# A change to a kernel

A Trainium2 kernel in raw Bass. Each change is traced through the code before it is run; then its result is given, and at the end why.

## The inputs

From the reference program:

~~~python
kernel_name = 'mk_flamingo_gated_d1_seqx_r8_3669c9'
~~~

The reference program's inputs, by name, type and shape:

~~~text
x: float32 [32, 128, 128]
ctx_1024: float32 [32, 120, 128]
mask_SxS2_ik0: int32 [128, 120]
g_xattn: float32 [1]
g_ffn: float32 [1]
L0_xattn_Wq: float32 [128, 128]
L0_xattn_bq: float32 [128]
L0_xattn_Wk: float32 [128, 128]
L0_xattn_bk: float32 [128]
L0_xattn_Wv: float32 [128, 128]
L0_xattn_bv: float32 [128]
L0_xattn_Wo: float32 [128, 128]
L0_xattn_bo: float32 [128]
L0_ffn_gate_w: float32 [128, 8]
L0_ffn_gate_b: float32 [8]
L0_ffn_w1: float32 [8, 128, 512]
L0_ffn_b1: float32 [8, 512]
L0_ffn_w2: float32 [8, 512, 128]
L0_ffn_b2: float32 [8, 128]
~~~

## The kernel

This version passes the check below. Parts that the changes do not touch are left out, as marked.

~~~python
from contextlib import ExitStack
import concourse.bass as bass
from concourse import mybir
F32 = mybir.dt.float32
F32R = mybir.dt.float32r
I32 = mybir.dt.int32
U32 = mybir.dt.uint32
ALU = mybir.AluOpType
ACT = mybir.ActivationFunctionType
AX_X = mybir.AxisListType.X
B, LQ, D = 32, 128, 128
LK = 120
NH, DK = 16, 8
NE, FF = 8, 512
NC = FF // 128
GB = 4
NG = B // GB
HG = 4
NHG = NH // HG
NP = GB * NHG
TOK = GB * LQ
KEYS = GB * LK
EPS = 1e-5
MASKED = -1e30
NR = GB * NG + 6
EXTRAS = {0: (("V", 0), ("C", 1)), 1: (("K", 1), ("PROJ", -1)),
          2: (("Z", 1), ("Q", 1)), 3: (("Z2", -1), ("GATE", -1))}
FIRST = ("C", "K", "Z", "Q", "V")
SB = (5, 1, 2)
NB = len(SB)
SB0 = [sum(SB[:b]) for b in range(NB)]
LAST = [SB0[b] + SB[b] for b in range(NB)]
TS = 256
TH = TS // 128
FULL = [(2 * n * TOK - NE * (TS - 1)) // TS for n in LAST[:-1]]
HS = 128
SINGLES = NE + 1
PAIRED = ((2 * NG * TOK + NE * (HS - 1)) // HS - SINGLES + 1) // 2
NTB = [n - b for n, b in zip(FULL + [PAIRED], [0] + FULL)] + [SINGLES]
UNIT = [TS] * NB + [HS]
NPH = len(NTB)
NTM = max(NTB)
CAP = NG * TOK
NJ = CAP // TS
ROWS = NE * CAP + NE * TS
W_B1 = FF + NC * D
W_B2 = W_B1 + NC
WROW = W_B2 + D
NW = 6
NZ = 6
ROUTE_1, ROUTE = 4, 17
R_COUNT = 10
R_POS = 13
NTAB = 12
ZW, Z_TOK, Z_EXP = D + 4, D, D + 1
NYO = 10
NDP = NYO + 6
TRASH = 2 + NDP * TS
UB = GB // 2
NU = B // UB
NYG = 6
NPT = 8
ZROW = 8 * ZW
NIT = 48
LEAD = TH + 1
OPENING = ((-2, (0, 1)), (-1, (2,)))
CA = NC // TH
PAIRS = 4
DRAIN_PAIRS = {32: 4, 33: 3, 34: 4, 35: 3, 36: 3, 37: 2}
NEVER = 10 ** 6
def tile_order():
    pairs = NTB[NB - 1]
    run = -(-pairs // ((SINGLES + 1) // 2))
    order, single = [(b, i) for b in range(NB - 1) for i in range(NTB[b])], 0
    for i in range(pairs):
        order.append((NB - 1, i))
        if i % run == run - 1:
            two = range(single, min(single + 2, SINGLES))
            order += [(NB, c) for c in two]
            single += len(two)
    return order + [(NB, c) for c in range(single, SINGLES)]
TILES = tile_order()
NT = len(TILES)
def halves(n):
    return UNIT[TILES[n][0]] // HS
HALF = [(n, r) for n in range(NT) for r in range(halves(n))]
NH2 = len(HALF)
HALF0 = [HALF.index((n, 0)) for n in range(NT)] + [NH2]
SUBS = 2 * (NH2 + TH)
def round_plan():
    subs, k, j = {}, B, 0
    while j < SUBS and k < NR:
        n = 2 * DRAIN_PAIRS.get(k, PAIRS)
        subs[k] = list(range(j, min(j + n, SUBS)))
        j, k = j + n, k + 1
    return subs
PLAN = round_plan()
OPEN = B - 1
ROUND_OF = {j: k for k, js in PLAN.items() for j in js}
PLANNED = len(ROUND_OF)
BEHIND = {1 + n: key for n, key in enumerate([(0, 4)] + [(1, part) for part in range(5)])}
BEHIND.update({PLANNED // 2 + n: key for n, key in enumerate([(2, part) for part in range(5)] + [(3, part) for part in range(4)])})
FIRST_SUB = min(PLAN, default=B)
LAST_U = min(NHG * (FIRST_SUB - 1) + 1, NHG * B - 1)
STEPS = [o[0] for o in OPENING] + list(range(SUBS // 2))
STEP = {i: m for m, i in enumerate(STEPS)}
def rows_in(i):
    if i < 0:
        return dict(OPENING)[i]
    return (i + LEAD,) if i + LEAD < NH2 else ()
def rows_out(i):
    return i - TH if i >= TH else None
def chunks(i):
    n, r = HALF[i]
    each = NC // halves(n)
    return range(r * each, (r + 1) * each)
ZT_THROUGH = [sum(1 for i in STEPS[:m + 1] if rows_in(i)) for m in range(len(STEPS))]
YO_THROUGH = [sum(1 for i in STEPS[:m + 1] if rows_out(i) is not None) for m in range(len(STEPS))]
H_THROUGH = [sum(len(chunks(i)) for i in range(a + 1)) for a in range(NH2)]
STEP_OF_ROWS = {q: m for m, i in enumerate(STEPS) for q in rows_in(i)}
def late_u(a):
    return a % 2 == 0
def in_u(n):
    return n % 2 == 1 and n <= LAST_U
def prior_t(n):
    return max([m for m in range(max(n - 3, 0), n) if in_u(m) == in_u(n)], default=-1)
def entries_of(k):
    G, p = divmod(k, GB)
    found = []
    for one in EXTRAS[p]:
        F = G + one[1] if one else -1
        if one and (0 < F if one[0] in FIRST else 0 <= F) and F < NG:
            found.append((one[0], F))
        else:
            found.append(None)
    if p == 1 and not found[0] and 0 <= G - 2 < NG:
        found[0] = ("RANK", G - 2)
    return found
def riding(F):
    return ("RANK", F) not in ENTRY
def entry_order():
    order = [(name, 0) for name in FIRST]
    for k in range(NR):
        order += [key for key in entries_of(k) if key]
    return {key: n for n, key in enumerate(order)}
ENTRY = entry_order()
def rank_with(k):
    G, p = divmod(k + 1, GB)
    return G - 2 if p == 1 and 0 <= G - 2 < NG and riding(G - 2) else None
def at(group, per_group, k):
    return group * per_group + k
def wait(eng, sem, value):
    if value > 0:
        eng.wait_ge(sem, value)
def build(nc, x, ctx, mask, g_x, g_f, wq, bq, wk, bk, wv, bv, wo, bo, gate_w, gate_b, w1, b1, w2, b2,
          ident, sel, iota, hmask, out):
    with ExitStack() as es:
        def sb(name, shape, dt=F32):
            return es.enter_context(nc.sbuf_tensor(name, shape, dt))
        def ps(name):
            return es.enter_context(nc.psum_tensor(name, [128, 512], F32))
        def sem(name):
            return es.enter_context(nc.semaphore(name))
        zs = nc.dram_tensor("zs", [ROWS, ZW], F32, kind="Internal").ap()
        res = nc.dram_tensor("res", [TRASH + 2 * B * LQ, D], F32, kind="Internal").ap()
        wpk = nc.dram_tensor("wpk", [NE, 128, WROW], F32, kind="Internal").ap()
        b2d = nc.dram_tensor("b2d", [NE, D], F32, kind="Internal").ap()
        X = sb("X", [128, B, D])
        ctx_sb = sb("ctx_sb", [LK, B, D])
        I = sb("I", [128, 128])
        I_r = sb("I_r", [128, 128], F32R)
        iota_sb = sb("iota_sb", [128, NE])
        it_i = sb("it_i", [128, NIT], I32)
        it = sb("it", [128, NIT])
        tok_i = sb("tok_i", [128, B], I32)
        tokf = sb("tokf", [128, B])
        tri_i = sb("tri_i", [128, 128], I32)
        tri = sb("tri", [128, 128], F32R)
        zero = sb("zero", [128, ZROW])
        one_f = sb("one_f", [128, 128])
        jt = sb("jt", [128, NJ])
        odd8 = sb("odd8", [128, NE])
        ones = sb("ones", [128, 128], F32R)
        ebase = sb("ebase", [128, NE])
        upto = sb("upto", [128, NE, NE])
        hm = sb("hm", [128, HG])
        mbias = sb("mbias", [128, LK])
        mb_r = sb("mb_r", [128, LK], F32R)
        mask_i = sb("mask_i", [128, LK], I32)
        mtmp = sb("mtmp", [128, 4])
        gx = sb("gx", [128, 1])
        gf = sb("gf", [128, 1])
        tx = sb("tx", [128, 1])
        tf = sb("tf", [128, 1])
        wq_sb = sb("wq_sb", [128, NHG, 32])
        wk_sb = sb("wk_sb", [128, NHG, 32])
        bq_raw = sb("bq_raw", [128, NHG])
        bk_raw = sb("bk_raw", [128, NHG])
        bqn = sb("bqn", [128, 1])
        bkn = sb("bkn", [128, 1])
        wv_sb = sb("wv_sb", [128, D])
        bv_sb = sb("bv_sb", [128, 1])
        bvb = sb("bvb", [128, 128])
        wo_sb = sb("wo_sb", [128, D])
        bo_sb = sb("bo_sb", [128, D])
        wg_sb = sb("wg_sb", [128, NE])
        bg_sb = sb("bg_sb", [128, NE])
        b2_sb = sb("b2_sb", [128, NE])
        b2t = sb("b2t", [NE, D])
        eps4 = sb("eps4", [128, GB])
        mhalf4 = sb("mhalf4", [128, GB])
        stat1 = sb("stat1", [128, GB, 6])
        mv1 = sb("mv1", [128, NG, GB, 2])
        rstd1 = sb("rstd1", [128, NG, 2, GB])
        stat2 = sb("stat2", [128, GB, 6])
        mv2 = sb("mv2", [128, GB, 2])
        rstd2 = sb("rstd2", [128, 2, GB])
        z1 = sb("z1", [128, GB, D])
        z2 = sb("z2", [128, 2, GB, ZW])
        z1T = sb("z1T", [128, TOK])
        cT = sb("cT", [128, KEYS])
        Q = sb("Q", [128, 2, TOK])
        Kb = sb("Kb", [128, 2, HG, KEYS])
        Kt = sb("Kt", [128, KEYS])
        Vm = sb("Vm", [LK, 2, GB * HG, NHG * (32 + DK)])
        oneV = sb("oneV", [LK, NHG, 32])
        nmax = sb("nmax", [128, 4, HG])
        P = sb("P", [128, 4, HG, LK])
        PT = sb("PT", [LK, NPT, HG * LQ])
        orec = sb("orec", [128, LQ])
        OT = sb("OT", [128, 2, TOK])
        xb = sb("xb", [128, GB, D])
        z2T = sb("z2T", [128, TOK])
        gs = sb("gs", [128, GB, NE])
        tot = sb("tot", [128, NE])
        top = sb("top", [128, GB, 8])
        idx = sb("idx", [128, GB, 8], U32)
        idxf = sb("idxf", [128, GB, 2])
        diff = sb("diff", [128, GB])
        ediff = sb("ediff", [128, GB])
        esum = sb("esum", [128, GB])
        prec = sb("prec", [128, GB])
        pw = sb("pw", [128, NG, 2, GB])
        hot = sb("hot", [128, NG, 2, GB, NE])
        Mh = sb("Mh", [128, GB, NE], F32R)
        CU = sb("CU", [128, B + 1, NE], F32R)
        pe8 = sb("pe8", [128, GB, NE])
        pm = sb("pm", [128, 2, GB, NE])
        posf = sb("posf", [128, NG, 2, GB])
        posu = sb("posu", [128, NG, 2, GB], U32)
        tcmp = sb("tcmp", [128, NE, NJ])
        nt8 = sb("nt8", [128, NE])
        all8 = sb("all8", [128, NE])
        g8 = sb("g8", [128, NE])
        st8 = sb("st8", [128, NE])
        left8 = sb("left8", [128, NE])
        used = sb("used", [128, NE + 1])
        first = sb("first", [128, NPH])
        tend = sb("tend", [128, NE, NE])
        end8 = sb("end8", [128, NE])
        icmp = sb("icmp", [128, NTM, NE])
        imul = sb("imul", [128, NTM, NE])
        exf = sb("exf", [128, NPH, NTM])
        stf = sb("stf", [128, NTM])
        rowa = sb("rowa", [128, NTM])
        rowt = sb("rowt", [128, NTM])
        tab = sb("tab", [128, NPH, 2, NTM], I32)
        wbuf = sb("wbuf", [128, NW, WROW])
        zin = sb("zin", [128, NZ, TH, ZW])
        zT = sb("zT", [128, 2, TS])
        H = sb("H", [128, 2, NC, TS])
        yo = sb("yo", [128, NYO, TH, D])
        dpos = sb("dpos", [128, NDP, TH], U32)
        dsum = sb("dsum", [128, NDP, TH])
        own_i = sb("own_i", [128, NDP * TH], I32)
        own = sb("own", [128, NDP, TH])
        yg = sb("yg", [128, NYG, UB, 2, D])
        spare = sb("spare", [128, 1])
# ... lines 279 to 344 left out
        N_FIRST = 16 * 5
        N_CONST = 16 * 9
        N_WPK = 16 * (NE + 3)
        X_PARTS = ((GB, 2 * GB), (2 * GB, B))
        C_PARTS = ((0, GB), (GB, 2 * GB), (2 * GB, B))
        def group_x(G):
            return X[:, G * GB:(G + 1) * GB, :]
        def batch_x(G, i):
            return X[:, G * GB + i, :]
        def bank(*key):
            return Sb[ENTRY[key]] if ENTRY[key] < NHG else Eb
        def ranked(eng, F):
            if riding(F):
                eng.wait_ge(rank_read, sum(1 for f in range(F + 1) if riding(f)))
            else:
                freed(eng, "RANK", F)
        def ready(eng, *key):
            eng.wait_ge(e_ready, ENTRY[key] + 1)
        def freed(eng, *key):
            eng.wait_ge(e_free, ENTRY[key] + 1)
        def copied(eng, n):
            if n >= 0 and n % NHG >= 2:
                eng.wait_ge(pt_act, 2 * (n // NHG) + n % NHG - 1)
            elif n >= 0:
                eng.wait_ge(pt_dve, 2 * (n // NHG) + n % NHG + 1)
        def t_bank(n):
            return Ub if in_u(n) else Tb
        def u_bank(a):
            return Tb if late_u(a) else Ub
        def y_bank(m):
            return Sb[m % 2]
        def sent(r, n):
            return 16 * sum(halves(m) for m in range(r, n, NYO))
        def stored(eng):
            for r in range(NYO):
                wait(eng, y_out[r], sent(r, NT))
        def table_ready(eng, ph):
            eng.wait_ge(table_step, NTAB * (ph + 1))
        def zt_part(q):
            return zT[:, q // 2 % 2, q % 2 * HS:q % 2 * HS + HS]
        def h_part(q):
            return slice(q % 2 * HS, q % 2 * HS + HS)
        def unit_x(u):
            return X[:, u * UB:(u + 1) * UB, :]
        @block.sync
        def _(sp):
# ... lines 391 to 421 left out
            def load_w(n):
                ph, i = TILES[n]
                wait(sp, yo_done, HALF0[max(n - NW + 1, 0)])
                if i == 0:
                    table_ready(sp, ph)
                e = sp.value_load(tab[0:1, ph, 1, i:i + 1], min_val=0, max_val=NE - 1)
                sp.dma_start(wbuf[:, n % NW, :], wpk[bass.ds(e, 1)].squeeze(0)).then_inc(w_in[n % NW], 16)
            def load_z(n):
                ph, i = TILES[n]
                if i == 0:
                    table_ready(sp, ph)
                    for q in range(2):
                        sp.wait_ge(scat[q], 16 * 2 * GB * ((LAST[min(ph, NB - 1)] + 1 - q) // 2))
                if n >= NZ:
                    sp.wait_ge(zt_done, ZT_THROUGH[STEP_OF_ROWS[HALF0[n - NZ + 1] - 1]])
                row = sp.value_load(tab[0:1, ph, 0, i:i + 1], min_val=0, max_val=ROWS - UNIT[ph])
                sp.dma_start(zin[:, n % NZ, 0:halves(n), :], zs[bass.ds(row, UNIT[ph])].rearrange("(h p) d -> p h d", p=128)
                             ).then_inc(z_in[n % NZ], 16)
            def load_results(u):
                if u >= NYG:
                    sp.wait_ge(comb_done, u - NYG + 1)
                sp.dma_start(yg[:, u % NYG, :, :, :].rearrange("p i k d -> p (i k) d"),
                             res[TRASH:].rearrange("(p c) d -> p c d", p=LQ)[:, 2 * UB * u:2 * UB * (u + 1), :]
                             ).then_inc(yg_in[u % NYG], 16)
            def result(u):
                sp.wait_ge(comb_done, u + 1)
                sp.dma_start(out[u * UB:(u + 1) * UB].rearrange("b q d -> q b d"), unit_x(u)).then_inc(out_done, 16)
            sp.wait_ge(wpk_done, N_WPK)
            w_next = z_next = 0
            for n in range(NT):
                ahead = FULL[-1] if ROUND_OF.get(2 * HALF0[n + 1] - 1, NEVER) <= GB * (NG + 1) + 1 else NT
                while z_next < min(n + NZ, ahead) or w_next < min(n + NW, ahead):
                    if z_next < min(n + NZ, ahead):
# ... lines 455 to 468 left out
        def _(pe):
            mm = nc.tensor.matmul
            def entry(*key):
                if ENTRY[key] >= len(FIRST):
                    pe.wait_ge(e_free, ENTRY[key])
                return bank(*key)
            def z_entry(G):
                a = entry("Z", G)
                pe.wait_ge(z1_done, G + 1)
                for i in range(GB):
                    last = nc.tensor.transpose(a[:, i * LQ:(i + 1) * LQ], z1[:, i, :], I[:])
                last.then_inc(e_ready, 1)
            def c_entry(G):
                a = entry("C", G)
                pe.wait_ge(in_ctx[min(G, 2)], 16)
                for i in range(GB):
                    last = nc.tensor.transpose(a[:, i * LK:(i + 1) * LK], ctx_sb[:, G * GB + i, :], I[0:LK, 0:LK])
                last.then_inc(e_ready, 1)
            def k_entry(G):
                a = entry("K", G)
                freed(pe, "C", G)
                mm(a[:, 0:KEYS], wk_sb[:].rearrange("p g r -> p (g r)"), cT[:], start=True, stop=True).then_inc(e_ready, 1)
            def q_entry(G):
                a = entry("Q", G)
                freed(pe, "Z", G)
                mm(a[:], wq_sb[:].rearrange("p g r -> p (g r)"), z1T[:], start=True, stop=True).then_inc(e_ready, 1)
            def v_entry(G):
                a = entry("V", G)
                freed(pe, "C", G)
                for i in range(GB):
                    last = mm(a[0:LK, i * D:(i + 1) * D], cT[:, i * LK:(i + 1) * LK], wv_sb[:], start=True, stop=True)
                last.then_inc(e_ready, 1)
            def add_mask(n):
                if n < NHG:
                    freed(pe, FIRST[n], 0)
                else:
                    pe.wait_ge(s_free, n - NHG + 1)
                mm(Sb[n % NHG][:, 0:HG * LK].rearrange("p (j k) -> p j k", j=HG), I_r[:],
                   mb_r[:].unsqueeze(1).broadcast_to((128, HG, LK)), start=True, stop=False)
            def scores(k):
                G, i = divmod(k, GB)
                if i == 0:
                    freed(pe, "Q", G)
                    pe.wait_ge(kb_done, G + 1)
                    pe.wait_ge(kb_first, 1)
                for g in range(NHG):
                    r = slice(32 * g, 32 * g + 32)
                    mm(Sb[g][:, 0:HG * LK].rearrange("p (j k) -> p j k", j=HG), Q[r, G % 2, i * LQ:(i + 1) * LQ],
                       Kb[r, G % 2, :, i * LK:(i + 1) * LK], start=False, stop=True,
                       tile_position=(32 * g, 0)).then_inc(s_ready, 1)
            def transposes(n):
                pe.wait_ge(s_free, n + 1)
                copied(pe, prior_t(n))
                for j in range(HG):
                    last = nc.tensor.transpose(t_bank(n)[0:LK, j * LQ:(j + 1) * LQ], P[:, n % 4, j, :], I[:])
                last.then_inc(t_ready, 1)
            def values(k):
                G, i = divmod(k, GB)
                copied(pe, NHG * k + 1)
                copied(pe, NHG * k + NHG - 1)
                if i == 0:
                    freed(pe, "V", G)
                pe.wait_ge(o_free, k + 1)
                for g in range(NHG):
                    for j in range(HG):
                        mm(Ob[32 * j:32 * j + 32, 0:LQ], Vm[:, G % 2, i * HG + j, 32 * g:32 * g + 32],
                           PT[:, (NHG * k + g) % NPT, j * LQ:(j + 1) * LQ],
                           start=(g == 0), stop=(g == NHG - 1), tile_position=(0, 32 * j))
            def sums(k):
                for g in range(NHG):
                    for j in range(HG):
                        last = mm(Ob[32 * j:32 * j + 32, LQ:2 * LQ], oneV[:, g, :],
                                  PT[:, (NHG * k + g) % NPT, j * LQ:(j + 1) * LQ],
                                  start=(g == 0), stop=(g == NHG - 1), tile_position=(0, 32 * j))
                F = rank_with(k)
                if F is not None:
                    last = ranks(F, Ob[:, 2 * LQ:512])
                last.then_inc(pv_done, 1)
            def proj_entry(G):
                a = entry("PROJ", G)
                pe.wait_ge(o_free, at(G, GB, GB) + 1)
                for i in range(GB):
                    last = mm(a[:, i * D:(i + 1) * D], OT[:, G % 2, i * LQ:(i + 1) * LQ], wo_sb[:], start=True, stop=True)
                last.then_inc(e_ready, 1)
            def z2_entry(F):
                a = entry("Z2", F)
                pe.wait_ge(z2_done, F + 1)
                for i in range(GB):
                    last = nc.tensor.transpose(a[:, i * LQ:(i + 1) * LQ], z2[:, F % 2, i, 0:D], I[:])
                last.then_inc(e_ready, 1)
            def gate_entry(F):
                a = entry("GATE", F)
                freed(pe, "Z2", F)
                for i in range(GB):
                    last = mm(a[:, i * NE:(i + 1) * NE], z2T[:, i * LQ:(i + 1) * LQ], wg_sb[:], start=True, stop=True)
                last.then_inc(e_ready, 1)
            def ranks(F, a):
                c0 = F * GB
                pe.wait_ge(route_step, at(F, ROUTE, R_COUNT))
                mm(a[:, 0:GB * NE], tri[:], Mh[:].rearrange("p i e -> p (i e)"), start=True, stop=False)
                last = mm(a[:, 0:GB * NE], ones[:], CU[:, c0:c0 + GB, :].rearrange("p i e -> p (i e)"), start=False,
                          stop=True)
                if F + 1 in LAST:
                    last = mm(a[:, GB * NE:(GB + 1) * NE], ones[:], CU[:, c0 + GB, :], start=True, stop=True)
                return last
            def rank_entry(F):
                a = entry("RANK", F)
                ranks(F, a).then_inc(e_ready, 1)
            entries = {"Z": z_entry, "C": c_entry, "K": k_entry, "Q": q_entry, "V": v_entry, "PROJ": proj_entry,
                       "Z2": z2_entry, "GATE": gate_entry, "RANK": rank_entry}
            def first_product(a):
# ... lines 580 to 582 left out
                if a >= 2:
                    pe.wait_ge(h_done, H_THROUGH[a - 2])
                elif late_u(a):
                    copied(pe, NHG * B - 1)
                else:
# ... lines 588 to 615 left out
            def pair(keys):
                for j in keys:
                    i, q = divmod(j, 2)
                    if q == 1:
                        y_step(i)
                    elif i < NH2:
                        first_product(i)
            def round_(k):
# ... lines 624 to 649 left out
            c_entry(0)
            pe.wait_ge(in_first, N_FIRST)
            k_entry(0)
            z_entry(0)
            pe.wait_ge(prep_dve, 5)
            add_mask(0)
            add_mask(1)
            q_entry(0)
            add_mask(2)
            add_mask(3)
            scores(0)
            pe.wait_ge(in_wv, 16)
            v_entry(0)
            pe.wait_ge(in_const, N_CONST)
            nc.tensor.transpose(Ob[0:NE, D:2 * D], b2_sb[:], I[:]).then_inc(b2p_ready, 1)
            for k in range(NR):
                round_(k)
            pair(range(PLANNED, SUBS))
        @block.scalar
        def _(act):
            def exps(n):
                act.wait_ge(max_done, n + 1)
                wait(act, t_ready, n - 3)
                a = Sb[n % NHG]
                for j in range(HG):
                    ins = nc.scalar.activation(P[:, n % 4, j, :], a[:, j * LK:(j + 1) * LK], ACT.Exp,
                                               bias=nmax[:, n % 4, j:j + 1])
                ins.then_inc(s_free, 1)
            def copy_pt(n):
                act.wait_ge(t_ready, n + 1)
                wait(act, pv_done, n // NHG - 1)
                nc.scalar.copy(PT[:, n % NPT, :], t_bank(n)[0:LK, :]).then_inc(pt_act, 1)
            def evict(name, G):
                key = (name, G)
                a = bank(*key)
                if name == "Z":
                    ready(act, *key)
                    nc.scalar.copy(z1T[:], a[:]).then_inc(e_free, 1)
                elif name == "V":
                    ready(act, *key)
                    if G == 0:
                        act.wait_ge(const_done, 3)
                    nc.scalar.copy(Vm[:, G % 2, :, :].rearrange("p b (g c) -> p (b g) c", g=NHG)[:, :, 0:DK],
                                   a[0:LK, :].rearrange("p (h d) -> p h d", d=DK)).then_inc(e_free, 1)
                elif name == "C":
                    ready(act, *key)
                    nc.scalar.copy(cT[:], a[:, 0:KEYS]).then_inc(e_free, 1)
                elif name == "K":
                    ready(act, *key)
                    wait(act, kb_done, G)
                    nc.scalar.activation(Kt[:], a[:, 0:KEYS], ACT.Identity, bias=bkn[:, 0:1]).then_inc(e_free, 1)
                elif name == "Z2":
                    ready(act, *key)
                    nc.scalar.copy(z2T[:], a[:]).then_inc(e_free, 1)
                elif name == "Q":
                    ready(act, *key)
                    nc.scalar.activation(Q[:, G % 2, :], a[:], ACT.Identity, bias=bqn[:, 0:1]).then_inc(e_free, 1)
            def hidden(a):
                n = HALF[a][0]
                act.wait_ge(u_ready, a + 1)
                q = (HALF0[n + 1] - 1 if halves(n) == TH else a) - 2 * TH
                if q >= 0:
                    act.wait_ge(y_ready, STEP[q + TH] + 1)
                w = halves(n) * HS
                for c, h in enumerate(chunks(a)):
                    half = H[:, a // 2 % 2, h, :] if halves(n) == TH else H[:, a // 2 % 2, h, h_part(a)]
                    nc.scalar.activation(half, u_bank(a)[:, c * w:(c + 1) * w], ACT.Relu,
                                         bias=wbuf[:, n % NW, W_B1 + h:W_B1 + h + 1]).then_inc(h_done, 1)
            def pair(keys):
                for j in keys:
                    if j % 2 == 0 and j // 2 < NH2:
                        hidden(j // 2)
            def round_(k):
                ks = PLAN.get(k, [])
                G, p = divmod(k, GB)
                first, second = entries_of(k)
                if k < B:
                    exps(NHG * k)
                pair(ks[0:1])
                if k < B:
                    exps(NHG * k + 1)
                if first:
                    evict(*first)
                if k == 0:
                    evict("V", 0)
                    act.wait_ge(in_const, N_CONST)
                    nc.scalar.activation(tx[:], gx[:], ACT.Tanh).then_inc(tanh_done, 1)
                    nc.scalar.activation(tf[:], gf[:], ACT.Tanh).then_inc(tanh_done, 1)
                    act.wait_ge(b2p_ready, 1)
                    nc.scalar.copy(b2t[:], Ob[0:NE, D:2 * D]).then_inc(b2t_done, 1)
                if k < B:
                    exps(NHG * k + 2)
                pair(ks[2:3])
                if k < B:
                    exps(NHG * k + 3)
                if second:
                    evict(*second)
                pair(ks[4:5])
                if k < B:
                    copy_pt(NHG * k + 2)
                    copy_pt(NHG * k + 3)
                pair(ks[6:7])
                if p == 0 and 0 <= G - 2 < NG:
                    act.wait_ge(route_step, at(G - 2, ROUTE, ROUTE_1))
                    nc.scalar.activation(ediff[:], diff[:], ACT.Exp).then_inc(ediff_done, 1)
            evict("C", 0)
            act.wait_ge(prep_dve, 3)
            evict("K", 0)
            evict("Z", 0)
            evict("Q", 0)
            for k in range(NR):
                round_(k)
            pair(range(PLANNED, SUBS))
            for u in range(NU):
                act.wait_ge(yg_in[u % NYG], 16 * (u // NYG + 1))
                for i in range(u * UB, (u + 1) * UB):
                    G, r = divmod(i, GB)
                    second = yg[:, u % NYG, i % UB, 1, :]
                    ins = nc.scalar.activation(second, second, ACT.Copy, scale=pw[:, G, 1, r:r + 1])
                ins.then_inc(weighed, 1)
        @block.gpsimd
        def _(pool):
            def rstd(mv, r, done, G):
                nc.gpsimd.tensor_tensor(r[:, 0, :], mv[:, :, 1], eps4[:], ALU.add).then_inc(done, 1)
                pool.wait_ge(done, at(G, 2, 1))
                nc.gpsimd.tensor_tensor(r[:, 1, :], r[:, 0, :], mhalf4[:], ALU.pow).then_inc(done, 1)
            def normalise(dst, G, mv, r, done, r_done, batches=range(GB)):
                pool.wait_ge(r_done, at(G, 2, 2))
                for i in batches:
                    ins = nc.gpsimd.tensor_scalar(dst[:, i, :], batch_x(G, i), mv[:, i, 0:1], r[:, 1, i:i + 1],
                                                  ALU.subtract, ALU.mult)
                if batches[-1] == GB - 1:
                    ins.then_inc(done, 1)
            def masked_keys(G, heads):
                if heads[0] == 0:
                    freed(pool, "K", G)
                    if G >= 2:
                        pool.wait_ge(s_ready, NP * (G - 1))
                for j in heads:
                    ins = nc.gpsimd.tensor_scalar(Kb[:, G % 2, j, :], Kt[:], hm[:, j:j + 1], None, ALU.mult)
                if heads[-1] == HG - 1:
                    ins.then_inc(kb_done, 1)
            def residual_base(G):
                if G >= 1:
                    freed(pool, "PROJ", G - 1)
                nc.gpsimd.tensor_tensor(xb[:], group_x(G), bo_sb[:].unsqueeze(1).broadcast_to((128, GB, D)),
                                        ALU.add).then_inc(xb_done, 1)
            def behind_sums(k):
                if 1 <= k <= B:
                    pool.wait_ge(pv_done, k)
            def scatter(F, part, parts):
                if part == 0:
                    if F == 0:
                        pool.wait_ge(zs_clear, 16)
                    pool.wait_ge(z2_done, F + 1)
                    pool.wait_ge(route_step, at(F, ROUTE, R_POS))
                for i in range(GB):
                    for k in range(2):
                        if (2 * i + k) * parts // (2 * GB) != part:
                            continue
                        nc.gpsimd.indirect_dma_start(
                            out=zs, out_offset=bass.IndirectOffsetOnAxis(ap=posu[:, F, k, i:i + 1], axis=0),
                            in_=z2[:, F % 2, i, :], in_offset=None).then_inc(scat[F % 2], 16)
            def scatter_out(i):
                q = rows_out(i)
                if q is None:
                    return
                n, h = HALF[q]
                pool.wait_ge(yo_done, q + 1)
                nc.gpsimd.indirect_dma_start(
                    out=res, out_offset=bass.IndirectOffsetOnAxis(ap=dpos[:, n % NDP, h:h + 1], axis=0),
                    in_=yo[:, n % NYO, h, :], in_offset=None).then_inc(y_out[n % NYO], 16)
            def half(F, n):
                if 0 <= F < NG - 1:
                    scatter(F, n, 2 * GB)
            def queries(G, batches):
                if 2 <= G < NG:
                    normalise(z1, G, mv1[:, G], rstd1[:, G], z1_done, rstd1_done, batches)
            def keys(G, j):
                if G < NG:
                    masked_keys(G, (j,))
            def rows(F):
                if 0 <= F < NG:
                    pool.wait_ge(ln2_step, at(F, 2, 2))
                    rstd(mv2[:], rstd2[:], rstd2_done, F)
                    if F >= 2:
                        pool.wait_ge(scat[F % 2], 16 * 2 * GB * (F // 2))
                    normalise(z2[:, F % 2, :, 0:D], F, mv2[:], rstd2[:], z2_done, rstd2_done)
            def round_(k):
                G, p = divmod(k, GB)
                if p == 0 and k < B:
                    if G >= 1:
                        ready(pool, "Z", G)
                    queries(G + 1, (0, 1))
                    behind_sums(k)
                    half(G - 3, 2)
                    queries(G + 1, (2,))
                    half(G - 3, 3)
                    queries(G + 1, (3,))
                    half(G - 3, 4)
                elif p == 1 and k < B:
                    behind_sums(k)
                    half(G - 3, 5)
                    keys(G + 1, 0)
                    half(G - 3, 6)
                    keys(G + 1, 1)
                    half(G - 3, 7)
                elif p == 2 and k < B:
                    rows(G - 1)
                    keys(G + 1, 2)
                elif p == 3 and k < B:
                    keys(G + 1, 3)
                    behind_sums(k)
                    half(G - 2, 0)
                    residual_base(G)
                    half(G - 2, 1)
                    if G + 2 < NG:
                        pool.wait_ge(ln1_step, at(G + 2, 2, 2))
                        rstd(mv1[:, G + 2], rstd1[:, G + 2], rstd1_done, G + 2)
                else:
                    if k == B:
                        behind_sums(k)
                        for n in range(2, 2 * GB):
                            half(G - 3, n)
                    elif k == B + 1:
                        rows(G - 1)
                    elif k == B + 2:
                        for n in range(2 * GB):
                            half(G - 2, n)
                    elif k == B + 5:
                        for part in range(GB):
                            scatter(G - 2, part, GB)
                for j in PLAN.get(k - 1, []) + (PLAN[k] if k == NR - 1 else []):
                    if j % 2:
                        scatter_out(j // 2)
            nc.gpsimd.memset(eps4[:], EPS)
            nc.gpsimd.memset(mhalf4[:], -0.5)
            nc.gpsimd.iota(it_i[:], pattern=[[1, NIT]], base=0, channel_multiplier=0).then_inc(prep_pool, 1)
            nc.gpsimd.iota(tri_i[:], pattern=[[1, 128]], base=0, channel_multiplier=-1).then_inc(prep_pool, 1)
            nc.gpsimd.iota(tok_i[:], pattern=[[2, B]], base=TRASH, channel_multiplier=2 * B)
            nc.gpsimd.iota(own_i[:], pattern=[[128, NDP * TH]], base=2, channel_multiplier=1).then_inc(prep_pool, 1)
            nc.gpsimd.memset(zero[:], 0.0).then_inc(prep_pool, 1)
            nc.gpsimd.memset(CU[:, 0, :].bitcast(F32), 0.0)
            nc.gpsimd.memset(z2[:, :, :, D:ZW], 0.0)
            nc.gpsimd.memset(oneV[:], 0.0).then_inc(const_done, 1)
            pool.wait_ge(const_done, 1)
            for g in range(NHG):
                nc.gpsimd.memset(oneV[:, g, DK * g:DK * g + DK], 1.0)
            pool.wait_ge(ln1_step, at(0, 2, 2))
            rstd(mv1[:, 0], rstd1[:, 0], rstd1_done, 0)
            nc.gpsimd.memset(Vm[:, 0, :, :], 0.0).then_inc(const_done, 1)
            freed(pool, "K", 0)
            nc.gpsimd.tensor_scalar(Kb[:, 0, 0, :], Kt[:], hm[:, 0:1], None, ALU.mult).then_inc(kb_done, 1)
            nc.gpsimd.memset(Vm[:, 1, :, :], 0.0).then_inc(const_done, 1)
            pool.wait_ge(ln1_step, at(1, 2, 2))
            rstd(mv1[:, 1], rstd1[:, 1], rstd1_done, 1)
            ready(pool, "Z", 0)
            normalise(z1, 1, mv1[:, 1], rstd1[:, 1], z1_done, rstd1_done)
            pool.wait_ge(prep_dve, 16)
            pool.wait_ge(o_free, 1)
            for k in range(NR):
                round_(k)
            for j in range(PLANNED, SUBS):
                if j % 2:
                    scatter_out(j // 2)
        @block.vector
        def _(dve):
            v = nc.vector
            def apart():
                v.memset(spare[0:1, :], 0.0)
            def stats(stat, mv, G, step):
                wait(dve, step, at(G, 2, 0))
                for i in range(GB):
                    ins = v.bn_stats(stat[:, i, :], batch_x(G, i))
                ins.then_inc(step, 1)
                dve.wait_ge(step, at(G, 2, 1))
                apart()
                for i in range(GB):
                    ins = v.bn_aggr(mv[:, i, :], stat[:, i, :])
                ins.then_inc(step, 1)
            def row_max(n):
                dve.wait_ge(s_ready, n + 1)
                if n >= 4:
                    dve.wait_ge(s_free, n - 3)
                v.tensor_reduce(nmax[:, n % 4, :], Sb[n % NHG][:, 0:HG * LK].rearrange("p (j k) -> p j k", j=HG),
                                AX_X, ALU.max, negate=True).then_inc(max_done, 1)
            def copy_pt(n):
                dve.wait_ge(t_ready, n + 1)
                wait(dve, pv_done, n // NHG - 1)
                v.tensor_copy(PT[:, n % NPT, :], t_bank(n)[0:LK, :]).then_inc(pt_dve, 1)
            def slots(F, a):
                ins = v.tensor_tensor(pe8[:], a[:, 0:GB * NE].rearrange("p (i e) -> p i e", i=GB),
                                      ebase[:].unsqueeze(1).broadcast_to((128, GB, NE)), ALU.add)
                if F + 1 in LAST:
                    ins = v.tensor_scalar(tot[:], a[:, GB * NE:(GB + 1) * NE],
                                          float(-HS if F + 1 == NG else 1 - TS), None, ALU.add)
                return ins
            def unload(k):
                dve.wait_ge(pv_done, k + 1)
                G, i = divmod(k, GB)
                v.reciprocal(orec[:], Ob[:, LQ:2 * LQ]).then_inc(orec_done, 1)
                F = rank_with(k)
                if F is not None:
                    slots(F, Ob[:, 2 * LQ:512]).then_inc(rank_read, 1)
                dve.wait_ge(orec_done, k + 1)
                if i == 0 and G >= 2:
                    ready(dve, "PROJ", G - 2)
                v.tensor_tensor(OT[:, G % 2, i * LQ:(i + 1) * LQ], Ob[:, 0:LQ], orec[:], ALU.mult).then_inc(o_free, 1)
            def residual(G):
                ready(dve, "PROJ", G)
                dve.wait_ge(xb_done, G + 1)
                v.tensor_tensor(group_x(G), bank("PROJ", G)[:].rearrange("p (i d) -> p i d", i=GB), xb[:],
                                ALU.add).then_inc(e_free, 1)
            def route(F, part):
                count = [(0, 0, ROUTE_1, R_COUNT, R_COUNT, R_POS)[part]]
                def then(ins, needed=True):
                    count[0] += 1
                    ins.then_inc(route_step, 1)
                    if needed:
                        dve.wait_ge(route_step, at(F, ROUTE, count[0]))
                if part == 0:
                    ready(dve, "GATE", F)
                    v.tensor_tensor(gs[:], bank("GATE", F)[:, 0:GB * NE].rearrange("p (i e) -> p i e", i=GB),
                                    bg_sb[:].unsqueeze(1).broadcast_to((128, GB, NE)),
                                    ALU.add).then_inc(e_free, 1)
                elif part == 1:
                    freed(dve, "GATE", F)
                    apart()
                    for i in range(GB):
                        ins = v.max(top[:, i, :], gs[:, i, :])
                    then(ins)
                    apart()
                    for i in range(GB):
                        ins = v.max_index(idx[:, i, :], top[:, i, :], gs[:, i, :])
                    then(ins)
                    then(v.tensor_tensor(diff[:], top[:, :, 1], top[:, :, 0], ALU.subtract), False)
                    then(v.tensor_copy(idxf[:], idx[:, :, 0:2]))
                    assert count[0] == ROUTE_1
                elif part == 2:
                    dve.wait_ge(route_step, at(F, ROUTE, ROUTE_1))
                    c0 = F * GB
                    for k in range(2):
                        ins = v.tensor_tensor(hot[:, F, k, :, :], iota_sb[:].unsqueeze(1).broadcast_to((128, GB, NE)),
                                              idxf[:, :, k].unsqueeze(2).broadcast_to((128, GB, NE)), ALU.is_equal)
                    then(ins)
                    then(v.tensor_tensor(Mh[:], hot[:, F, 0, :, :], hot[:, F, 1, :, :], ALU.add))
                    for i in range(GB):
                        then(v.tensor_tensor(CU[:, c0 + i + 1, :], CU[:, c0 + i, :].bitcast(F32),
                                             Mh[:, i, :].bitcast(F32), ALU.add))
                    assert count[0] == R_COUNT
                elif part == 3:
                    ready(dve, "RANK", F)
                    slots(F, bank("RANK", F)).then_inc(e_free, 1)
                elif part == 4:
                    ranked(dve, F)
                    then(v.tensor_tensor(pm[:], hot[:, F, :, :, :], pe8[:].unsqueeze(1).broadcast_to((128, 2, GB, NE)), ALU.mult))
                    then(v.tensor_reduce(posf[:, F, :, :], pm[:], AX_X, ALU.add))
                    dve.wait_ge(z2_done, F + 1)
                    v.tensor_copy(z2[:, F % 2, :, Z_TOK], tokf[:, F * GB:(F + 1) * GB])
                    v.tensor_copy(z2[:, F % 2, :, Z_EXP], idxf[:, :, 0])
                    then(v.tensor_copy(posu[:, F, :, :], posf[:, F, :, :]), False)
                    assert count[0] == R_POS
                else:
                    dve.wait_ge(ediff_done, F + 1)
                    then(v.tensor_scalar(esum[:], ediff[:], 1.0, None, ALU.add))
                    then(v.reciprocal(prec[:], esum[:]))
                    then(v.tensor_scalar(pw[:, F, 0, :], prec[:], tf[:, 0:1], None, ALU.mult))
                    then(v.tensor_tensor(pw[:, F, 1, :], pw[:, F, 0, :], ediff[:], ALU.mult), False)
                    assert count[0] == ROUTE
            def table(b, part):
                nt = NTB[b]
                count = [(0, 1, 5, 9, NTAB)[part]]
                def then(ins, needed=True):
                    count[0] += 1
                    ins.then_inc(table_step, 1)
                    if needed:
                        dve.wait_ge(table_step, NTAB * b + count[0])
                if part == 0:
                    if b < NB:
                        ranked(dve, LAST[b] - 1)
                        v.tensor_tensor(tcmp[:], jt[:].unsqueeze(1).broadcast_to((128, NE, NJ)),
                                        tot[:].unsqueeze(2).broadcast_to((128, NE, NJ)),
                                        ALU.is_lt).then_inc(tot_read, 1)
                        dve.wait_ge(tot_read, b + 1)
                        then(v.tensor_reduce(all8[:], tcmp[:], AX_X, ALU.add))
                    else:
                        v.scalar_tensor_tensor(odd8[:], all8[:], float(TS), tot[:], ALU.mult, ALU.subtract).then_inc(tot_read, 1)
                        dve.wait_ge(tot_read, NB + 1)
                        v.tensor_scalar(odd8[:], odd8[:], float(HS), None, ALU.is_lt).then_inc(tot_read, 1)
                        dve.wait_ge(tot_read, NB + 2)
                        then(v.scalar_tensor_tensor(all8[:], all8[:], 2.0, odd8[:], ALU.mult, ALU.add))
                elif part == 1:
                    then(v.tensor_tensor(nt8[:], all8[:], used[:, 0:NE], ALU.subtract), False)
                    then(v.tensor_tensor(g8[:], all8[:], used[:, 1:NE + 1], ALU.subtract))
                    then(v.tensor_tensor(tend[:], upto[:], nt8[:].unsqueeze(1).broadcast_to((128, NE, NE)), ALU.mult))
                    then(v.tensor_reduce(end8[:], tend[:], AX_X, ALU.add))
                    assert count[0] == 5
                elif part == 2:
                    then(v.tensor_tensor(icmp[:, 0:nt, :], end8[:].unsqueeze(1).broadcast_to((128, nt, NE)),
                                         it[:, 0:nt].unsqueeze(2).broadcast_to((128, nt, NE)), ALU.is_le))
                    then(v.tensor_tensor(imul[:, 0:nt, :], icmp[:, 0:nt, :], g8[:].unsqueeze(1).broadcast_to((128, nt, NE)),
                                         ALU.mult), False)
                    then(v.tensor_reduce(exf[:, b, 0:nt], icmp[:, 0:nt, :], AX_X, ALU.add))
                    then(v.tensor_reduce(stf[:, 0:nt], imul[:, 0:nt, :], AX_X, ALU.add))
                    assert count[0] == 9
                elif part == 3:
                    then(v.scalar_tensor_tensor(rowa[:, 0:nt], exf[:, b, 0:nt], float(CAP // UNIT[b]), it[:, 0:nt], ALU.mult, ALU.add))
                    v.tensor_scalar(tab[:, b, 1, 0:nt], exf[:, b, 0:nt], float(NE - 1), None, ALU.min)
                    then(v.scalar_tensor_tensor(rowt[:, 0:nt], rowa[:, 0:nt], first[:, b:b + 1], stf[:, 0:nt], ALU.add,
                                                ALU.subtract))
                    then(v.tensor_scalar(tab[:, b, 0, 0:nt], rowt[:, 0:nt], float(UNIT[b]), float(ROWS - UNIT[b]), ALU.mult,
                                         ALU.min), False)
                    assert count[0] == NTAB
                else:
                    def kept(ins, n):
                        ins.then_inc(used_step, 1)
                        dve.wait_ge(used_step, 5 * b + n)
                    kept(v.tensor_tensor(st8[:], end8[:], nt8[:], ALU.subtract), 1)
                    kept(v.tensor_scalar(left8[:], st8[:], -1.0, float(nt), ALU.mult, ALU.add), 2)
                    kept(v.scalar_tensor_tensor(left8[:], left8[:], 0.0, nt8[:], ALU.max, ALU.min), 3)
                    kept(v.tensor_tensor(used[:, 0:NE], used[:, 0:NE], left8[:], ALU.add), 4)
                    if b < NB - 1:
                        kept(v.tensor_scalar(first[:, b + 1:b + 2], used[:, 0:1], 1.0, None, ALU.add), 5)
                    else:
                        kept(v.tensor_scalar(used[:, 0:NE], used[:, 0:NE], float(TH), None, ALU.mult), 5)
                        kept(v.tensor_scalar(first[:, NB:NB + 1], used[:, 0:1], float(TH), None, ALU.add), 6)
            def y_step(i):
                m = STEP[i]
                y = y_bank(m)
                dve.wait_ge(y_ready, m + 1)
                rows = rows_in(i)
                if rows:
                    n, h = HALF[rows[-1]]
                    hs = halves(n)
                    if rows[0] == HALF0[n]:
                        b, c = TILES[n]
                        v.scalar_tensor_tensor(dsum[:, n % NDP, 0:hs], zin[:, n % NZ, 0:hs, Z_EXP], exf[:, b, c:c + 1],
                                               zin[:, n % NZ, 0:hs, Z_TOK], ALU.not_equal, ALU.add).then_inc(dsum_done, 1)
                    if h == hs - 1:
                        dve.wait_ge(dsum_done, n + 1)
                        v.tensor_tensor(dpos[:, n % NDP, 0:hs], dsum[:, n % NDP, 0:hs], own[:, n % NDP, 0:hs], ALU.max)
# ... lines 1091 to 1103 left out
            def step(keys):
                for j in keys:
                    if j % 2:
                        y_step(j // 2)
                        if j // 2 in BEHIND:
                            table(*BEHIND[j // 2])
            def combine(u):
                for i in range(u * UB, (u + 1) * UB):
                    G, r = divmod(i, GB)
                    dve.wait_ge(yg_in[u % NYG], 16 * (u // NYG + 1))
                    v.scalar_tensor_tensor(batch_x(G, r), yg[:, u % NYG, i % UB, 0, :], pw[:, G, 0, r:r + 1], batch_x(G, r),
                                           ALU.mult, ALU.add).then_inc(comb_first, 1)
                dve.wait_ge(comb_first, UB * (u + 1))
                dve.wait_ge(weighed, u + 1)
                v.tensor_tensor(unit_x(u), unit_x(u), yg[:, u % NYG, :, 1, :], ALU.add).then_inc(comb_done, 1)
            done = [0]
            def made(ins, needed=True):
                done[0] += 1
                ins.then_inc(prep_dve, 1)
                if needed:
                    dve.wait_ge(prep_dve, done[0])
            def round_(k):
# ... lines 1126 to 1151 left out
                if second and second[0] in taken:
                    taken[second[0]](second[1])
                if p == 0 and 0 <= G - 2 < NG:
                    route(G - 2, 2)
                if p == 1 and 0 <= G - 2 < NG and G >= NG - 1:
                    route(G - 2, 4)
                if p == 1 and G - 2 == NG - 1:
                    route(G - 2, 5)
                step(ks[5:6])
                step(ks[7:8])
                if p == 1 and 0 <= G - 1 < NG:
                    freed(dve, "PROJ", G - 1)
                    apart()
                    stats(stat2, mv2[:], G - 1, ln2_step)
                if p == 2 and 0 <= G - 2 < NG:
                    if G < NG - 1:
                        route(G - 2, 4)
                    route(G - 2, 5)
# ... lines 1170 to 1174 left out
                if G - 2 == LAST[0] and p == 0:
                    table(0, 3)
                if k + 2 < NG:
                    if k == 0:
                        dve.wait_ge(in_x[1], 16)
                    stats(stat1, mv1[:, k + 2], k + 2, ln1_step)
                if p == 3 and 0 <= G - 1 < NG:
                    route(G - 1, 1)
                if k == OPEN:
# ... lines 1184 to 1233 left out
def kernel(x, ctx_1024, mask_SxS2_ik0, g_xattn, g_ffn, L0_xattn_Wq, L0_xattn_bq, L0_xattn_Wk, L0_xattn_bk,
# ... lines 1235 to 1241 left out
    def stacked(w):
        return np.ascontiguousarray(np.transpose(np.asarray(w)[rows], (2, 0, 1)))
    def stacked_bias(b):
        return np.ascontiguousarray(np.asarray(b)[rows].T)
# ... lines 1246 to 1265 left out
    for name, v in arrays.items():
        named[f"in_{name}"] = v
        args.append(nc.dram_tensor(f"in_{name}", v.shape, mybir.dt.from_np(v.dtype), kind="ExternalInput").ap())
    out = nc.dram_tensor("out_0", (B, LQ, D), F32, kind="ExternalOutput").ap()
# ... lines 1270 to 1273 left out
~~~

## The check

Each version is built for the chip and then run in the instruction-level simulator with its race detector on. The run must end, and the outputs must be finite and agree with the reference within bounds. A version can fail by a data race, a semaphore race, a deadlock, NaN or inf, wrong values, a read of memory that it has not written, or a refusal by the build. The simulator fills memory that was never written with NaN and refuses most reads of bytes that still belong to an earlier tile.

## Change 1, to the kernel above

~~~diff
--- before.py
+++ after.py
@@ -100,6 +100,8 @@
 PLANNED = len(ROUND_OF)
 BEHIND = {1 + n: key for n, key in enumerate([(0, 4)] + [(1, part) for part in range(5)])}
 BEHIND.update({PLANNED // 2 + n: key for n, key in enumerate([(2, part) for part in range(5)] + [(3, part) for part in range(4)])})
+BESIDE = {5 + n: (NG - 2, n) for n in range(2 * GB)}
+BESIDE.update({17 + n: (NG - 1, n) for n in range(2 * GB)})
 FIRST_SUB = min(PLAN, default=B)
 LAST_U = min(NHG * (FIRST_SUB - 1) + 1, NHG * B - 1)
 STEPS = [o[0] for o in OPENING] + list(range(SUBS // 2))
@@ -822,6 +824,10 @@
             def half(F, n):
                 if 0 <= F < NG - 1:
                     scatter(F, n, 2 * GB)
+            def beside(i):
+                if i in BESIDE:
+                    F, n = BESIDE[i]
+                    scatter(F, n, 2 * GB)
             def queries(G, batches):
                 if 2 <= G < NG:
                     normalise(z1, G, mv1[:, G], rstd1[:, G], z1_done, rstd1_done, batches)
@@ -873,15 +879,10 @@
                             half(G - 3, n)
                     elif k == B + 1:
                         rows(G - 1)
-                    elif k == B + 2:
-                        for n in range(2 * GB):
-                            half(G - 2, n)
-                    elif k == B + 5:
-                        for part in range(GB):
-                            scatter(G - 2, part, GB)
                 for j in PLAN.get(k - 1, []) + (PLAN[k] if k == NR - 1 else []):
                     if j % 2:
                         scatter_out(j // 2)
+                        beside(j // 2)
             nc.gpsimd.memset(eps4[:], EPS)
             nc.gpsimd.memset(mhalf4[:], -0.5)
             nc.gpsimd.iota(it_i[:], pattern=[[1, NIT]], base=0, channel_multiplier=0).then_inc(prep_pool, 1)
@@ -912,6 +913,8 @@
             for j in range(PLANNED, SUBS):
                 if j % 2:
                     scatter_out(j // 2)
+                    beside(j // 2)
+                    beside(j // 2)
         @block.vector
         def _(dve):
             v = nc.vector
~~~

### Trace

1. The hunks, in order.
- Constants: `BESIDE` maps y-step indices 5..12 to `(NG - 2, n)`, so F=6, and 17..24 to `(NG - 1, n)`, so F=7, with n = 0..7.
- Pool helper `beside(i)`: calls `scatter(F, n, 2 * GB)`. It touches `z2[:, F % 2]`, `posu`, DRAM `zs` and `scat[F % 2]`.
- Pool `round_`: drops the F=6 scatters at k=B+2 and the F=7 scatters at k=B+5. `beside(j // 2)` now follows each `scatter_out`.
- Pool tail loop over `range(PLANNED, SUBS)`: adds `beside(j // 2)` twice in a row.

2. Numbers. NG=8, B=32, NR=38. `round_plan` with `DRAIN_PAIRS` 4,3,4,3,3,2 gives subs 0-7 (k=32), 8-13 (33), 14-21 (34), 22-27 (35), 28-33 (36) and 34-37 (37), so PLANNED=38. LAST=[5,6,8]. FULL=[(5120-2040)//256, (6144-2040)//256]=[12,16]. PAIRED=(71-9+1)//2=31. NTB=[12,4,15,9]. Tiles 0..15 have two halves each, and tile 16 is the first of phase 2 (half 32).

3. Where does each `beside` run? Pool runs PLAN[k-1] in round k, plus PLAN[37] at k=37. Round 34 covers i=4,5,6, round 35 covers i=7..10, round 36 covers i=11..13, and round 37 covers i=14..16 and then 17,18. The tail starts at j=39, i=19. F=6 therefore gets each of n=0..7 once (i=5..12). F=7 gets n=0,1 once (i=17,18) and n=2..7 at i=19..24, where both added lines run.

4. Are the parts a correct split? With parts=8, `(2 * i + k) * parts // (2 * GB)` equals 2i+k, so each n is one DMA. The old F=7 call used four parts of two DMAs. A single pass over n gives the same eight DMAs, so the split itself is sound.

5. Are the sources ready? `scatter` waits for `z2_done` and `route_step` R_POS only at part 0. For F=6 that is i=5 in round 34, the same round as before. For F=7 it is i=17. Vector writes `posu` for F=7 in `route(7, 4)`, under `p == 1 and ... G >= NG - 1` at k=37. Pool waits for it after `scatter_out(17)`, which needs yo_done 16. Vector reaches route(7,4) before `step(ks[5:6])`, and Pool holds only later scatters meanwhile. Yo slots are reused at tile 10, half 20, i=22, so no wait returns to Pool. Later parts follow part 0 on Pool's own stream, so the data is ready.

6. Is `z2` overwritten during the later scatters? Slot 0 (F=6) would be rewritten by F=8 and slot 1 by F=9; `rows` stops at F<8. `rows(7)` at k=33 waits `scat[1]` at 16*8*3=384, which F=1,3,5 supply. F=5's last parts are issued at k=32. This closes.

7. Can the delay deadlock? SP is in order. At n<=8, sub 4n+3 is in ROUND_OF, so `ahead` is 16; from n=9 it is NT. `load_z(16)` comes at n=11. It may block until the scatters of i=24. Those need yo_done 23, from the y-step at i=24, whose incoming rows are half 27 of tile 13. Tiles through 15 already have z loaded, and w was loaded through 15 in iteration n=10. Table 2 part 3 is behind i=19+3=22. No printed edge requires tile 16 before i=24. Lines 455-468 and part of first_product and y_step are left out; nothing printed forms a cycle.

8. Do the counts on `scat` still mean what `load_z` needs? For phase 2 the wait is `scat[q], 16 * 2 * GB * ((LAST[min(ph, NB - 1)] + 1 - q) // 2)`. For q=0 it is 128*4=512 and for q=1 it is 128*4=512. On scat[0], F=0,2,4,6 supply exactly 512. On scat[1], F=1,3,5 supply 384, and F=7 now supplies 14 DMAs of 16, which is 224, for a total of 608. The threshold needs only 8 of the 14.

9. Which eight? In issue order they are n=0,1,2,2,3,3,4,4, ending at i=21. So 512 can be reached before n=5,6,7 (i=22,23,24) are even issued. Does another wait on `load_z(16)` cover them?
- `zt_done` for half 21 is the step at i=18.
- `load_w(15)`, earlier on SP, needs yo_done HALF0[10]=20, about i=21.
- `table_ready(sp, 2)` needs all 12 increments of table 2, and part 3 is called after `y_step(22)`.

None reaches i=24. After y_step(22), SP may issue a read of 256 `zs` rows while n=5,6,7 (batch 2's second expert, batch 3's two) are unwritten or in flight. If those rows lie in the tile, it reads stale bytes. Later phase 2 and 3 tiles have no further scat wait, because the wait is under `i == 0`. The suspicion stands: scatter and load have lost their order.

10. Are the duplicate pairs a fault by themselves? At i=19 Pool issues `indirect_dma_start(out=zs, ... posu[:, 7, k, i:i+1])` twice with no wait between. Both name the same 128 rows. The Trainium skill's DMA page says two DMAs on the same engine or queue are not ordered, and only the completion semaphore orders them. These are two unordered writes of the same DRAM bytes. The data is equal, so a finite result could survive, but the accesses race. Ordinary scatters escape this because each `posu` slot is unique to its token and choice.

11. How does the semaphore side look? Several DMAs in flight share scat[1], and the 512 wait can now be met by a duplicate instead of the needed DMA. The skill warns that a shared semaphore can be filled by the later DMA. Formally that is a semaphore ambiguity as well, met when SP waits for tile 16, after the duplicate writes of i=19 have been issued.

12. Does the last trip add more? i=25 and above are outside BESIDE, so the tail ends with 12 issues for six parts. `scat` is waited on nowhere else printed after `rows(7)`. Lines 391-421, 455-468 and `kernel` are partly left out and are not relied on.

13. Weighing. The moved schedule is sound by itself; the repeated `beside(j // 2)` in the tail breaks it. First met, on every schedule, are two unordered scatters to the same `zs` rows at i=19. Next is the tile-16 load of `zs` past a wait filled by duplicates, with n=5..7 outstanding. The semaphore ambiguity is the same fault seen from the wait, and wrong values would be the symptom if no detector saw the bytes. The forecast is a data race on `zs`.

Verdict before the run: it fails with a data race (chance of passing: 9 in 100).

### Result

The version failed with a data race.

~~~text
RaceCondition: Single-core race (core 0)
WRITE(zs) without proper synchronization with prior op WRITE(zs) that updates scat1 to 432, but this WRITE only waited on scat1 >= 384. Both are SDMA packets (numbered per (queue, engine) ring, over the whole run, in the order their producers registered them): prior is packet #76 on SWDGE queue 0 (qPoolDynamic) engine 0; current is packet #77 on SWDGE queue 0 (qPoolDynamic) engine 0: same ring (engine 0), but no packet from #76 up to (not including) #77 carries DMB or WB, and a bit on the later packet itself orders nothing before it. Remedy: DMB or WB on the earlier packet (or one between them [cut]
Prior Instruction I-7012 :  PL DMACopy out=[dt.float32@zs_set:[[132, 34816], [1, 132]]] in=[dt.float32@z2_set+660:[[1056, 128], [1, 132]], dt.uint32@posu_set+57:[[64, 128], [1, 1]], R[Pool_last_index_7010]] queue=qPoolDynamic mode=Copy oob_is_err=True cce_op=AluOpType.bypass single_packet=False ant_dge_precooked=False  update:S[scat1]+=16
Current Instruction I-7015 :  PL DMACopy out=[dt.float32@zs_set:[[132, 34816], [1, 132]]] in=[dt.float32@z2_set+660:[[1056, 128], [1, 132]], dt.uint32@posu_set+57:[[64, 128], [1, 1]], R[Pool_last_index_7013]] queue=qPoolDynamic mode=Copy oob_is_err=True cce_op=AluOpType.bypass single_packet=False ant_dge_precooked=False  update:S[scat1]+=16
~~~

## Trying a fix

Step 10 found it. I-7012 and I-7015 are the paired `beside(j // 2)` calls at i=19: both have posu_set+57, which is F=7, k=0, batch 1 (n=2). The prior raises scat1 to 432 = 384 + 3*16, while the current has waited only for 384. One call must go.

~~~diff
--- before.py
+++ after.py
@@ -915,5 +915,4 @@
                     scatter_out(j // 2)
                     beside(j // 2)
-                    beside(j // 2)
         @block.vector
         def _(dve):
~~~

Each n of F=7 is then issued once, so no row of `zs` is written twice, and scat[1] reaches 512 only when all of F=1,3,5,7 has landed. That also restores the order of the tile 16 load behind i=24. The remaining risk is a cycle: Sync now truly blocks until i=24, while Tensor and Vector need tiles only through 15 by then. Left-out lines could add an edge, yet a pass is likely. Chance of passing: 90 in 100.

The patched version passed the check.

The run confirms that with each F=7 part issued once the check passes and no cycle shows, in the simulator only: the patched version was not run on a chip. The patch cures the fault and keeps the moved schedule whole. "no row of `zs` is written twice" holds for the scatters alone, since the wait on `zs_clear` points to a likely earlier fill. That later tiles are not needed before i=24 rests partly on left-out lines.

## Why change 1 failed

The rule that decides is in the message and on the Trainium skill's DMA page: one ring does not order a later write after an earlier write; the completion semaphore does that. Before the change each part was issued once.

The twins carry equal bytes. By the code a chip could still be harmed: `scat[1]` can reach 512 from the DMAs issued by i=21 alone, and tile 16 may read rows before their scatter has landed. That damage was not run.

The trace in hindsight. The forecast was right, by the right cause. Step 10 decided it, and the message confirms the kind of pair that it describes.

Step 9 is false in "Later phase 2 and 3 tiles have no further scat wait": the first phase 3 tile has i == 0 and waits again for 512 on both semaphores. The value is the same, so the finding stands.

Step 5 leans on `step(ks[5:6])`, which is empty at k=37 because `PLAN[37]` has four entries. Where steps 17 and 18 stand in Vector's round is left out.

The early filling of `scat[1]` in steps 9 and 11 is supported by the code but not reported. The patched version lacks it. Its pass supports steps 5, 6 and 7 in the simulator only.

To carry over. When DMA issues are moved into a second loop, count the issues of each part in every loop that runs it: a repeated scatter that does not wait for the first one's completion races with its twin, and its increments can fill a cumulative semaphore wait before the remaining parts are issued.
